# A change to a kernel

A Trainium2 kernel in raw Bass. Each change is traced through the code before it is run; then its result is given, and at the end why.

## The inputs

From the reference program:

~~~python
kernel_name = 'mk_metaformer_d1_conv_nchw384_r4_bbacc4'
~~~

The reference program's inputs, by name, type and shape:

~~~text
x: float32 [4, 96, 56, 56]
L0_conv_xl: float32 [1]
L0_conv_qkv_w: float32 [288, 96]
L0_conv_proj_w: float32 [96, 96]
L0_conv_proj_b: float32 [96]
L0_ffn_gate_w: float32 [96, 4]
L0_ffn_gate_b: float32 [4]
L0_ffn_w1: float32 [4, 96, 384]
L0_ffn_b1: float32 [4, 384]
L0_ffn_w2: float32 [4, 384, 96]
L0_ffn_b2: float32 [4, 96]
~~~

## The kernel

This version passes the check below. Parts that the changes do not touch are left out, as marked.

~~~python
from contextlib import ExitStack
import numpy as np
import concourse.bass as bass
from concourse import mybir
F32 = mybir.dt.float32
F16 = mybir.dt.float16
ALU = mybir.AluOpType
ACT = mybir.ActivationFunctionType
AX = mybir.AxisListType
B, C, H, W = 4, 96, 56, 56
SP = 8
G = H // SP
GP = G + 2
N = G * G
K9 = 3 * GP
PT = 2 * W
TU = SP * W // PT
UT = TU * PT
U = B * G
T = G * TU
IMG = H * W
TOK = B * IMG
HEADS = 8
HD = C // HEADS
E = 4
HID = 4 * C
CH = HID // 128
CB = C + 1
WS = 64.0
BANK = 512
ZONE = 32
NEG = -1.0e30
def constants():
    p = np.arange(128)
    cell = (p % W) // SP + 1
    col = np.arange(GP)
    near = np.where(np.abs(col[None] - cell[:, None]) <= 1, 0.0, NEG)
    e = np.arange(E)
    below = np.tile((e[None, :] < e[:, None]).reshape(1, E * E), (128, 1))
    rank = np.tile((e - 1.5)[None], (128, 1))
    table = np.concatenate([np.eye(128), np.tile(near, (1, 3)), below, rank], axis=1)
    inner = np.zeros((GP, GP))
    inner[1:-1, 1:-1] = 1.0
    row = np.tile(np.concatenate([inner.reshape(-1), np.zeros(9)]), (1, B))
    return table.astype(np.float32), row.astype(np.float32)
AW = GP * GP + 9
def build(nc, x, xtok, table, inner, wqkv, wproj, bproj, gate_w, gate_b, w1, b1, w2, b2, gates, out):
    with ExitStack() as ctx:
        def sb(name, shape, dt=F32):
            return ctx.enter_context(nc.sbuf_tensor(name, shape, dt))
        def sem(name):
            return ctx.enter_context(nc.semaphore(name))
# ... lines 53 to 63 left out
        wproj_sb = sb("wproj_sb", [CB, C])
        gate_hl = sb("gate_hl", [CB, 2 * E], F16)
        w1_hi = sb("w1_hi", [CB, E * HID], F16)
        w1_lo = sb("w1_lo", [CB, E * HID], F16)
        w2_hi = sb("w2_hi", [128, E * CH, C], F16)
        w2_lo = sb("w2_lo", [128, E * CH, C], F16)
        b2_sb = sb("b2_sb", [C, E])
        gate_st = sb("gate_st", [CB, E])
        xt = sb("xt", [PT, 2, T, CB])
        xm = xt[:, 1, :, 0:C]
        x16 = xt[:, 0, :, :].rearrange("p t c -> p (t c)").bitcast(F16)[:, 0:2 * T * C].rearrange(
            "p (t h c) -> p t h c", h=2, c=C)
        st = sb("st", [PT, T, 6])
        mom = sb("mom", [PT, 5, T])
        rstd = sb("rstd", [PT, T])
        minus_half = sb("minus_half", [PT, 1])
        sf = sb("sf", [C, GP * GP])
        sf16 = sb("sf16", [C, 2, GP * GP], F16)
        aff = sb("aff", [PT, T, K9])
        affs = sb("affs", [PT, 2, T])
        aff16 = sb("aff16", [PT, T, 3 * ZONE], F16)
        affT = sb("affT", [3 * ZONE, TOK], F16)
        sft = sb("sft", [CB, B * N])
        zeros = sb("zeros", [PT, CB])
        sftT = sb("sftT", [N, B, C])
        srec = sb("srec", [N, B])
        sfn = sb("sfn", [C, B, N])
        xnC = sb("xnC", [C, 2, IMG], F16)
        qk = xnC[0:HD, :, :].rearrange("p h n -> p (h n)").bitcast(F32)
        q = qk[:, 0:HEADS * B * N].rearrange("p (h n) -> p h n", h=HEADS)
        k = qk[:, HEADS * B * N:2 * HEADS * B * N].rearrange("p (h n) -> p h n", h=HEADS)
# ... lines 95 to 105 left out
        STAGED = 2 * E * (HID + CH * C)
        big = sb("big", [128, max(8 * CH * UT, STAGED + 2 * T * CB)], F16)
        w1_st = big[0:CB, 0:2 * E * HID].bitcast(F32)
        w2_st = big[:, 2 * E * HID:2 * E * HID + 2 * E * CH * C].bitcast(F32)
        prob = big[0:N, 0:2 * B * HEADS * N].bitcast(F32).rearrange("p (b h n) -> p b h n", b=B, h=HEADS)
        probT = big[0:N, 2 * B * HEADS * N:4 * B * HEADS * N].bitcast(F32).rearrange(
            "p (b h n) -> p b h n", b=B, h=HEADS)
        images = [xt[:, 0, :, :], xt[:, 1, :, :],
                  big[0:PT, STAGED:STAGED + 2 * T * CB].bitcast(F32).rearrange("p (t c) -> p t c", c=CB)]
        HW_ = CH * UT
        h32 = [big[:, 2 * i * HW_:2 * (i + 1) * HW_].bitcast(F32).rearrange("p (c n) -> p c n", c=CH)
               for i in range(2)]
        hh = [big[:, (4 + i) * HW_:(5 + i) * HW_].rearrange("p (c n) -> p c n", c=CH) for i in range(2)]
        hl = [big[:, (6 + i) * HW_:(7 + i) * HW_].rearrange("p (c n) -> p c n", c=CH) for i in range(2)]
        gb = [sb(f"gb{i}", [C, E, UT]) for i in range(3)]
        res = [sb(f"res{i}", [C, UT]) for i in range(3)]
        acc = [sb(f"acc{i}", [C, UT]) for i in range(2)]
        ps = ctx.enter_context(nc.psum_tensor("ps", [128, 8, BANK], F32))
        names = """consts_in xa_in0 xa_in1 xa_in2 xb_in0 xb_in1 xb_in2 xm_in0 xm_in1 init_done pool_init weights_ready weights_step zeros_step
            moments_ready rstd_ready xn_ready sf_ready xnC_done
            hi_ready lo_ready grid_step logits_done shifted exp_ready aff_ready aff_hi aff_lo sft_done sft_ready affT_done affT_ready
            attn_pe attn_dve attn_act attn_step so_hi so_lo norm1_step norm3_step
            side_done side_read x2_ready x2_hi x2_lo xhl_ready gate_shifted gate_exp gate_ready gT_copied gates_out
            z_done hh_ready h_ready hl_ready y_done y_read sum_done unit_in0 unit_in1 unit_in2
            out_stored0 out_stored1 out_stored2""".split()
        S = {n: sem(n) for n in names}
        N_CONST = 11
        N_POOL = 5
        CUT = 4
        def image(b):
            return images[b % 3]
        LOGITS, SUPER = (0, 1, 5, 6), 7
        def turn_order():
            for b in range(B + 1):
                if b < B:
                    for r in range(G):
                        yield "xn", b, r
                if b > 0:
                    for r in range(G):
                        yield "aff", b - 1, r
        turns = list(turn_order())
        def turn_bank(kind, b, r):
            return 2 + turns.index((kind, b, r)) % 3
        def turn_before(kind, b, r):
            n = turns.index((kind, b, r))
            return turns[n - 3] if n >= 3 else None
        block = ctx.enter_context(nc.Block())
        def rowcols(b, r):
            return bass.ds(b * IMG + r * UT, UT)
        SIDE, Y = 7, 6
        PIX, MEAN, SCALE, TURN, GATE, GT = 2, 9, 11, 13, 20, 26
        early = {PIX + r: ("pix", r) for r in range(G)} | {TURN + r: ("turn", r) for r in range(G)}
        early |= {GATE: ("gate", 0), GT: ("gT", 0)}
        SLOTS = G * E
# ... lines 160 to 166 left out
        def visit(b, kind, r):
            if isinstance(b, int) and b == -1:
                return alone.index((kind, r))
            if isinstance(b, int) and b == B - 1:
                return len(alone) + (B - 1) * len(order) + r
            return b * len(order) + (len(alone) + order.index((kind, r)))
        def banks_of(b):
            n = BANK // C
            return (2 * b, range(0, n)), (2 * b + 1, range(n, G))
        def buf(r):
            return r % 2 if r < G - 1 else 2
        def uses(b, r):
            return b * 3 + (r // 2 + 1) if r < G - 1 else b + 1
        @block.sync
        def _(sp):
            def load_phase1(b):
                for part, t0, t1 in (("a", 0, CUT * TU), ("b", CUT * TU, T)):
                    sp.dma_start(image(b)[:, t0:t1, 0:C], xtok[:, b, t0:t1, :]
                                 ).then_inc(S[f"x{part}_in{b % 3}"], 16)
            load_phase1(0)
            for dst, src in ((tab[:], table), (wqkv_sb[:], wqkv), (wproj_sb[0:C, :], wproj),
                             (wproj_sb[C:CB, :], bproj), (gate_st[0:C, :], gate_w), (gate_st[C:CB, :], gate_b)):
                sp.dma_start(dst, src).then_inc(S["consts_in"], 16)
            load_phase1(1)
            for dst, src in ((w1_st[0:C, :], w1), (w1_st[C:CB, :], b1), (w2_st, w2), (b2_sb[:], b2)):
                sp.dma_start(dst, src).then_inc(S["consts_in"], 16)
            sp.wait_ge(S["init_done"], 1)
            sp.dma_start(aoT[C:CB, :, :], inner.rearrange("o (b n) -> o b n", b=B)).then_inc(S["consts_in"], 16)
            load_phase1(2)
            for b in range(3, B):
                sp.wait_ge(S["sft_done"], b - 2)
                load_phase1(b)
            def load_unit(b, r, with_gates=True):
                k_ = buf(r)
                sp.dma_start(res[k_][:], x[:, rowcols(b, r)]).then_inc(S[f"unit_in{k_}"], 16)
                sp.dma_start(gb[k_][:], gates[:, rowcols(b, r)].unsqueeze(0).to_broadcast([C, E, UT])
                             ).then_inc(S[f"unit_in{k_}"], 16)
            def store_unit(b, r):
                k_ = buf(r)
                sp.wait_ge(S["sum_done"], b * SLOTS + ((r + 1) * E + 2))
                sp.dma_start(out[:, rowcols(b, r)], res[k_][:]).then_inc(S[f"out_stored{k_}"], 16)
                sp.wait_ge(S[f"out_stored{k_}"], uses(b, r) * 16)
            sp.wait_ge(S["gates_out"], 16)
            for r in (0, 1, G - 1):
                load_unit(0, r)
            with sp.Fori(0, B - 1) as b:
                for r in range(G):
                    store_unit(b, r)
                    if r < 4:
                        load_unit(b, r + 2)
                    else:
                        if r == 4:
                            sp.wait_ge(S["gates_out"], b * 16 + 32)
                        load_unit(b + 1, r - 4 if r < G - 1 else r)
            for r in range(G):
                store_unit(B - 1, r)
                if r < 4:
                    load_unit(B - 1, r + 2)
        @block.gpsimd
        def _(pool):
            pool.memset(minus_half[:], -0.5).then_inc(S["pool_init"], 1)
            pool.wait_ge(S["pool_init"], 1)
            def inverse_deviation(n):
                pool.wait_ge(S["moments_ready"], n + 1)
                pool.tensor_tensor(rstd[:], mom[:, 4, :], minus_half[:].to_broadcast([PT, T]),
                                   ALU.pow).then_inc(S["rstd_ready"], 1)
            inverse_deviation(0)
            for n, (what, value) in enumerate(((xt[:, :, :, C:CB], 1.0), (images[2][:, :, C:CB], 1.0),
                                               (xhl[C:CB, 0, :], 1.0), (xhl[C:CB, 1, :], 0.0))):
                pool.memset(what, value).then_inc(S["pool_init"], 1)
                pool.wait_ge(S["pool_init"], n + 2)
            for n in range(1, B + 1):
                inverse_deviation(n)
            def high_part(img, r):
                pool.wait_ge(S["x2_ready"], img * G + (r + 1))
                pool.tensor_tensor(x16[:, r * TU:(r + 1) * TU, 0, :], xm[:, r * TU:(r + 1) * TU, :],
                                   zeros[:, 0:C].unsqueeze(1).to_broadcast([PT, TU, C]), ALU.add
                                   ).then_inc(S["x2_hi"], 1)
                pool.wait_ge(S["x2_hi"], img * G + (r + 1))
            for r in range(G):
                high_part(0, r)
            def add_experts(b, last):
                for r in range(G):
                    for e in range(E):
                        if not last and r * E + e == MEAN:
                            inverse_deviation(b + (B + 1))
                        if not last and 0 <= r * E + e - SCALE - 1 < G:
                            high_part(b + 1, r * E + e - SCALE - 1)
                        n = b * SLOTS + (r * E + e)
                        pool.wait_ge(S["y_read"], n + 2)
                        pool.wait_ge(S["sum_done"], n + 2)
                        pool.tensor_tensor(res[buf(r)][:], res[buf(r)][:], acc[e % 2][:], ALU.add
                                           ).then_inc(S["sum_done"], 1)
            with pool.Fori(0, B - 1) as b:
                add_experts(b, False)
            add_experts(B - 1, True)
        @block.scalar
        def _(act):
            act.wait_ge(S["init_done"], 1)
            def channel_major(b):
                for r in range(G):
                    act.wait_ge(S["xnC_done"], b * G + r + 1)
                    act.copy(xnC[:, 0, r * UT:(r + 1) * UT], ps[0:C, turn_bank("xn", b, r), 0:UT]
                             ).then_inc(S["hi_ready"], 1)
            channel_major(0)
            for b in range(B):
                act.wait_ge(S["shifted"], b + 1)
                act.activation(aff[:], aff[:], ACT.Exp, scale=float(C) ** -0.5 / (SP * SP)).then_inc(S["exp_ready"], 1)
                if b + 1 < B:
                    channel_major(b + 1)
                act.wait_ge(S["aff_ready"], b + 1)
                for zone in (0, 2):
                    act.copy(aff16[:, :, zone * ZONE:zone * ZONE + K9], aff[:]).then_inc(S["aff_hi"], 1)
                for r in range(G):
                    act.wait_ge(S["affT_done"], b * G + r + 1)
                    act.copy(affT[:, rowcols(b, r)], ps[0:3 * ZONE, turn_bank("aff", b, r), 0:UT // 2].bitcast(F16)
                             ).then_inc(S["affT_ready"], 1)
            act.wait_ge(S["attn_pe"], 3)
            act.copy(k.rearrange("p (a h) n -> p a (h n)", h=2), ps[0:HD, 4:8, 0:2 * B * N]
                     ).then_inc(S["attn_act"], 1)
            act.wait_ge(S["attn_dve"], 5)
            act.activation(prob, prob, ACT.Exp, scale=float(HD) ** -0.5).then_inc(S["attn_act"], 1)
            for b in range(B):
                act.wait_ge(S["attn_pe"], 9 + b)
                for bank, rows in banks_of(b):
                    ins = act.copy(so[0:ZONE, b * G + rows[0]:b * G + rows[-1] + 1, :],
                                   ps[0:ZONE, bank, 0:len(rows) * C].rearrange("p (n c) -> p n c", c=C))
                ins.then_inc(S["so_hi"], 1)
                act.wait_ge(S["so_hi"], 2 * b + 1)
                act.copy(so[ZONE:2 * ZONE, b * G:(b + 1) * G, :], so[0:ZONE, b * G:(b + 1) * G, :]
                         ).then_inc(S["so_hi"], 1)
            def side(b, slot, img):
                r = slot - TURN
                if 0 <= r < G:
                    n = visit(b, "turn", r)
                    act.wait_ge(S["side_done"], n + 1)
                    act.copy(xhl[0:C, :, rowcols(img, r)],
                             ps[0:C, SIDE, 0:UT].bitcast(F16).rearrange("p (h n) -> p h n", h=2)
                             ).then_inc(S["side_read"], 1)
                if slot == GATE + 1:
                    act.wait_ge(S["gate_shifted"], img + 1)
                    act.activation(gl[:], gl[:], ACT.Exp, scale=1.0 / WS).then_inc(S["gate_exp"], 1)
                if slot == GT:
                    n = visit(b, "gT", 0)
                    act.wait_ge(S["side_done"], n + 1)
                    act.copy(gT[:], ps[0:T * E, SIDE, 0:PT]).then_inc(S["side_read"], 1)
                    act.wait_ge(S["side_read"], n + 1)
                    act.dma_start(gates[:, bass.ds(img * IMG, IMG)].rearrange("e (t p) -> t e p", p=PT),
                                  gT[:]).then_inc(S["gates_out"], 16)
            def hidden(i, e):
                z = ps[:, CH * (e % 2):CH * (e % 2) + CH, 0:UT]
                act.wait_ge(S["z_done"], i + 1)
                act.wait_ge(S["y_done"], i)
                act.activation(hh[e % 2], z, ACT.Gelu, scale=1.0 / WS).then_inc(S["hh_ready"], 1)
                act.activation(h32[e % 2], z, ACT.Gelu, scale=1.0 / WS).then_inc(S["h_ready"], 1)
            def load_image(img):
                for part, (t0, t1) in enumerate(((0, CUT * TU), (CUT * TU, T))):
                    act.dma_start(xm[:, t0:t1, :], xtok[:, bass.ds(img, 1), t0:t1, :].rearrange(
                        "p o t c -> p (o t) c")).then_inc(S[f"xm_in{part}"], 16)
# ... lines 326 to 329 left out
            act.wait_ge(S["z_done"], 1)
            act.activation(hh[0], ps[:, 0:CH, 0:UT], ACT.Gelu, scale=1.0 / WS).then_inc(S["hh_ready"], 1)
            act.activation(h32[0], ps[:, 0:CH, 0:UT], ACT.Gelu, scale=1.0 / WS).then_inc(S["h_ready"], 1)
            with act.Fori(0, B - 1) as b:
                act.wait_ge(S["x2_lo"], b * G + G)
# ... lines 335 to 341 left out
        def _(dve):
            class Steps:
                def __init__(self, name):
                    self.sem, self.base, self.n = S[name], 0, 0
                def image(self, b, per):
                    assert self.n in (0, per), self.n
                    self.base, self.n = b * per, 0
                def mark(self, ins):
                    ins.then_inc(self.sem, 1)
                    self.n += 1
                def settle(self):
                    dve.wait_ge(self.sem, self.base + self.n)
                def link(self, ins):
                    self.mark(ins)
                    self.settle()
            s = Steps("zeros_step")
            s.mark(dve.memset(sf[:], 0.0))
            s.mark(dve.memset(sf16[:], 0.0))
            s.mark(dve.memset(zeros[:], 0.0))
            s.mark(dve.memset(aff16[:], 0.0))
            s.mark(dve.memset(so[:], 0.0))
            for n, (name, start) in enumerate((("y_done", 1), ("y_read", 1), ("h_ready", 1), ("sum_done", 2))):
                dve.memset(asm[:, 0, n:n + 1], 0.0).then_inc(S[name], start)
            s.settle()
            dve.memset(aoT[:], 0.0).then_inc(S["init_done"], 1)
            def moments(s, eps):
                me, mo, qe, qo = (st[:, :, i] for i in (1, 4, 2, 5))
                s.mark(dve.tensor_tensor(mom[:, 1, :], me, mo, ALU.subtract))
                s.mark(dve.tensor_tensor(mom[:, 0, :], me, mo, ALU.add))
                s.link(dve.tensor_tensor(mom[:, 2, :], qe, qo, ALU.add))
                s.mark(dve.scalar_tensor_tensor(out=mom[:, 3, :], in0=mom[:, 1, :], scalar=0.25,
                                                in1=mom[:, 1, :], op0=ALU.mult, op1=ALU.mult))
                s.mark(dve.tensor_scalar(mom[:, 0, :], mom[:, 0, :], 0.5, None, ALU.mult))
                s.link(dve.tensor_scalar(mom[:, 2, :], mom[:, 2, :], 1.0 / C, eps, ALU.mult, ALU.add))
                dve.tensor_tensor(mom[:, 4, :], mom[:, 3, :], mom[:, 2, :], ALU.add).then_inc(
                    S["moments_ready"], 1)
            def per_token(v, t0, t1):
                return v[:, t0:t1].unsqueeze(2).to_broadcast([PT, t1 - t0, C])
            def centre(img, r0, r1):
                t0, t1 = r0 * TU, r1 * TU
                return dve.tensor_tensor(img[:, t0:t1, :], img[:, t0:t1, :], per_token(mom[:, 0, :], t0, t1),
                                         ALU.subtract)
            def scale(img, r, ready):
                t0, t1 = r * TU, (r + 1) * TU
                dve.tensor_tensor(img[:, t0:t1, :], img[:, t0:t1, :], per_token(rstd, t0, t1), ALU.mult
                                  ).then_inc(ready, 1)
            def split_weights():
                s = Steps("weights_step")
                dve.wait_ge(S["consts_in"], 16 * N_CONST)
                s.mark(dve.tensor_copy(ident16[:], ident))
                for hi, lo, src in ((gate_hl[:, 0:E], gate_hl[:, E:2 * E], gate_st[:]),
                                    (w1_hi[:], w1_lo[:], w1_st),
                                    (w2_hi[:].rearrange("p a c -> p (a c)"),
                                     w2_lo[:].rearrange("p a c -> p (a c)"), w2_st)):
                    s.link(dve.tensor_scalar(hi, src, WS, None, ALU.mult))
                    s.mark(dve.scalar_tensor_tensor(out=lo, in0=src, scalar=WS, in1=hi, op0=ALU.mult,
                                                    op1=ALU.subtract))
                s.settle()
                dve.tensor_scalar(b2_sb[:], b2_sb[:], WS, None, ALU.mult).then_inc(S["weights_ready"], 1)
                dve.wait_ge(S["weights_ready"], 1)
            s = Steps("norm1_step")
            def statistics(b):
                for part, t0, t1 in (("a", 0, CUT * TU), ("b", CUT * TU, T)):
                    dve.wait_ge(S[f"x{part}_in{b % 3}"], 16 * (b // 3 + 1))
                    for t in range(t0, t1):
                        ins = dve.bn_stats(st[:, t, :], image(b)[:, t, 0:C])
                s.link(ins)
                moments(s, 1e-6)
                dve.wait_ge(S["moments_ready"], b + 1)
                s.mark(centre(image(b)[:, :, 0:C], 0, G))
            def finish_norm(b):
                s.settle()
                dve.wait_ge(S["rstd_ready"], b + 1)
                for r in range(G):
                    scale(image(b)[:, :, 0:C], r, S["xn_ready"])
            def channels(b):
                grid = Steps("grid_step")
                grid.base = b
                for r in range(G):
                    z = ps[0:C, turn_bank("xn", b, r), 0:UT]
                    dve.wait_ge(S["hi_ready"], b * G + r + 1)
                    dve.tensor_tensor(xnC[:, 1, r * UT:(r + 1) * UT], z, xnC[:, 0, r * UT:(r + 1) * UT],
                                      ALU.subtract)
                    dve.tensor_reduce(sf[:, (r + 1) * GP + 1:(r + 1) * GP + 1 + G],
                                      z.rearrange("p (i j s) -> p j i s", i=SP, s=SP), AX.XY, ALU.add
                                      ).then_inc(S["lo_ready"], 1)
                dve.wait_ge(S["lo_ready"], b * G + G)
                inner_rows = slice(GP, GP * (G + 1))
                grid.link(dve.tensor_copy(sf16[:, 0, inner_rows], sf[:, inner_rows]))
                dve.tensor_tensor(sf16[:, 1, inner_rows], sf[:, inner_rows], sf16[:, 0, inner_rows], ALU.subtract
                                  ).then_inc(S["sf_ready"], 1)
            statistics(0)
            finish_norm(0)
            channels(0)
            for b in range(B):
                if b + 1 < B:
                    statistics(b + 1)
                if b == 0:
                    split_weights()
                dve.wait_ge(S["logits_done"], b + 1)
                if b > 0:
                    dve.wait_ge(S["aff_hi"], 2 * b)
                    dve.wait_ge(S["aff_lo"], b)
                for half in range(2):
                    for n, bank in enumerate(LOGITS):
                        t0, t1 = n * 2 * TU, min((n + 1) * 2 * TU, T)
                        tiles = aff[:, t0:t1, :]
                        z = ps[0:PT, bank, 0:(t1 - t0) * 2 * K9].rearrange("p (t h n) -> p t h n", h=2, n=K9)
                        s.mark(dve.tensor_tensor(
                            tiles, z[:, :, half, :],
                            near[0:PT, :].unsqueeze(1).to_broadcast([PT, t1 - t0, K9]) if half == 0 else tiles,
                            ALU.add))
                    s.settle()
                s.link(dve.tensor_reduce(affs[:, 0, :], aff[:], AX.X, ALU.max))
                dve.tensor_tensor(aff[:], aff[:], affs[:, 0, :].unsqueeze(2).to_broadcast([PT, T, K9]),
                                  ALU.subtract).then_inc(S["shifted"], 1)
                if b + 1 < B:
                    finish_norm(b + 1)
                dve.wait_ge(S["exp_ready"], b + 1)
                s.link(dve.tensor_reduce(affs[:, 1, :], aff[:], AX.X, ALU.add))
                s.link(dve.reciprocal(affs[:, 1, :], affs[:, 1, :]))
                dve.tensor_tensor(aff[:], aff[:], affs[:, 1, :].unsqueeze(2).to_broadcast([PT, T, K9]),
                                  ALU.mult).then_inc(S["aff_ready"], 1)
                if b + 1 < B:
                    channels(b + 1)
                dve.wait_ge(S["aff_ready"], b + 1)
                dve.wait_ge(S["aff_hi"], b * 2 + 1)
                dve.tensor_tensor(aff16[:, :, ZONE:ZONE + K9], aff[:], aff16[:, :, 0:K9],
                                  ALU.subtract).then_inc(S["aff_lo"], 1)
                dve.wait_ge(S["sft_done"], b + 1)
                dve.tensor_copy(sft[:, bass.ds(b * N, N)].rearrange("p (i j) -> p i j", j=G),
                                ps[0:CB, 7, 0:GP * GP].rearrange("p (i j) -> p i j", j=GP)[:, 1:G + 1, 1:G + 1]
                                ).then_inc(S["sft_ready"], 1)
            s = Steps("attn_step")
            def grid(bank, rows, cols, n):
                return ps[0:rows, bank, 0:n * cols].rearrange("p (b c) -> p b c", b=n)
            dve.wait_ge(S["attn_pe"], 1)
            sT = grid(0, N, CB, B)
            s.link(dve.tensor_scalar(srec[:], sT[:, :, C], 1e-12, None, ALU.add))
            s.link(dve.reciprocal(srec[:], srec[:]))
            dve.tensor_tensor(sftT[:], sT[:, :, 0:C], srec[:].unsqueeze(2).to_broadcast([N, B, C]),
                              ALU.mult).then_inc(S["attn_dve"], 1)
            dve.wait_ge(S["attn_pe"], 2)
            dve.tensor_copy(sfn[:], grid(1, C, N, B)).then_inc(S["attn_dve"], 1)
            dve.wait_ge(S["attn_pe"], 3)
            dve.tensor_copy(q.rearrange("p (a h) n -> p a (h n)", h=2), ps[0:HD, 0:4, 0:2 * B * N]
                            ).then_inc(S["attn_dve"], 1)
            dve.wait_ge(S["attn_pe"], 4)
            dve.tensor_copy(vT[:], grid(0, N, C, B)).then_inc(S["attn_dve"], 1)
            dve.wait_ge(S["attn_pe"], 5)
            sc = ps[0:N, 4:8, 0:HEADS * N].rearrange("p b (h n) -> p b h n", h=HEADS)
            def stat(i):
                return asm[:, i, :].rearrange("p (b h) -> p b h", b=B)
            s.link(dve.tensor_reduce(stat(0), sc, AX.X, ALU.max))
            dve.tensor_tensor(prob, sc, stat(0).unsqueeze(3).to_broadcast([N, B, HEADS, N]),
                              ALU.subtract).then_inc(S["attn_dve"], 1)
            dve.wait_ge(S["attn_act"], 2)
            s.link(dve.tensor_reduce(stat(1), prob, AX.X, ALU.add))
            s.link(dve.reciprocal(asm[:, 2, :], asm[:, 1, :]))
            dve.wait_ge(S["attn_pe"], 6)
# ... lines 502 to 504 left out
            dve.tensor_tensor(ao[:].rearrange("p b (h d) -> p (b h) d", h=HEADS),
                              ps[0:N, 4, 0:B * C].rearrange("p (g d) -> p g d", d=HD),
                              asm[:, 2, :].unsqueeze(2).to_broadcast([N, B * HEADS, HD]),
                              ALU.mult).then_inc(S["attn_dve"], 1)
            dve.wait_ge(S["attn_pe"], 8)
            for b in range(B):
# ... lines 511 to 514 left out
            for b in range(B):
                dve.wait_ge(S["so_hi"], 2 * b + 1)
                for bank, rows in banks_of(b):
                    units = slice(b * G + rows[0], b * G + rows[-1] + 1)
                    ins = dve.tensor_tensor(so[2 * ZONE:3 * ZONE, units, :],
                                            ps[0:ZONE, bank, 0:len(rows) * C].rearrange("p (n c) -> p n c", c=C),
                                            so[0:ZONE, units, :], ALU.subtract)
                ins.then_inc(S["so_lo"], 1)
            s = Steps("norm3_step")
            PER = 24
            def side_first(b, slot, img):
                r = slot - PIX
                if 0 <= r < G:
                    if r == 0:
                        s.image(img, PER)
                    if r in (0, CUT):
                        dve.wait_ge(S[f"xm_in{r // CUT}"], img * 16 + 16)
                    dve.wait_ge(S["side_done"], visit(b, "pix", r) + 1)
                    rows = xm[:, r * TU:(r + 1) * TU, :]
                    dve.tensor_tensor(rows, rows, ps[0:PT, SIDE, 0:TU * C].rearrange("p (t c) -> p t c", c=C),
                                      ALU.add).then_inc(S["side_read"], 1)
            def side_last(b, slot, img):
                r = slot - PIX
                if 0 <= r < G:
                    dve.wait_ge(S["side_read"], visit(b, "pix", r) + 1)
                    for t in range(r * TU, (r + 1) * TU):
                        ins = dve.bn_stats(st[:, t, :], xm[:, t, :])
                    if r == G - 1:
                        s.link(ins)
                if slot == MEAN:
                    moments(s, 1e-5)
                    dve.wait_ge(S["moments_ready"], img + (B + 1))
                for k_, (r0, r1) in enumerate(((0, 2), (2, 4), (4, G))):
                    if slot == MEAN + k_:
                        s.mark(centre(xm, r0, r1))
                r = slot - SCALE
                if 0 <= r < G:
                    if r == 0:
                        s.settle()
                        dve.wait_ge(S["rstd_ready"], img + (B + 1))
                    scale(xm, r, S["x2_ready"])
                r = slot - SCALE - 1
                if 0 <= r < G:
                    dve.wait_ge(S["x2_hi"], img * G + (r + 1))
                    dve.wait_ge(S["x2_ready"], img * G + (r + 1))
                    rows = slice(r * TU, (r + 1) * TU)
                    dve.tensor_tensor(x16[:, rows, 1, :], xm[:, rows, :], x16[:, rows, 0, :], ALU.subtract
                                      ).then_inc(S["x2_lo"], 1)
                if slot == GATE + 1:
# ... lines 564 to 572 left out
            def over_experts(v):
                return v.unsqueeze(2).to_broadcast([PT, T, E])
            def gate_logits(b, img):
                n = visit(b, "gate", 0)
                dve.wait_ge(S["side_done"], n + 1)
                dve.tensor_reduce(gl[:], ps[0:PT, SIDE, 0:2 * T * E].rearrange("p (t h e) -> p t e h", h=2, e=E),
                                  AX.X, ALU.add).then_inc(S["side_read"], 1)
                dve.wait_ge(S["side_read"], n + 1)
                s.link(dve.tensor_reduce(gs[:, 0, :], gl[:], AX.X, ALU.max))
                dve.tensor_tensor(gl[:], gl[:], over_experts(gs[:, 0, :]), ALU.subtract
                                  ).then_inc(S["gate_shifted"], 1)
            pair = gc[:].rearrange("p t (e j) -> p t e j", e=E)
            def gate_probabilities(img):
                dve.wait_ge(S["gate_exp"], img + 1)
                s.link(dve.tensor_reduce(gs[:, 1, :], gl[:], AX.X, ALU.add))
                s.link(dve.reciprocal(gs[:, 1, :], gs[:, 1, :]))
                s.link(dve.tensor_tensor(gl[:], gl[:], over_experts(gs[:, 1, :]), ALU.mult))
            def gate_pairs():
                s.link(dve.tensor_tensor(pair, gl[:].unsqueeze(2).to_broadcast([PT, T, E, E]),
                                         gl[:].unsqueeze(3).to_broadcast([PT, T, E, E]), ALU.is_ge))
                s.link(dve.tensor_tensor(gc[:], gc[:], below[0:PT, :].unsqueeze(1).to_broadcast([PT, T, E * E]),
                                         ALU.mult))
            def gate_ranks():
                s.mark(dve.tensor_reduce(ga[:, 0, :, :], pair, AX.X, ALU.add))
                s.link(dve.tensor_reduce(ga[:, 1, :, :], gc[:].rearrange("p t (e j) -> p t j e", e=E), AX.X,
                                         ALU.add))
                s.link(dve.tensor_tensor(ga[:, 0, :, :], ga[:, 0, :, :], ga[:, 1, :, :], ALU.subtract))
            def gate_chosen():
                s.link(dve.tensor_tensor(ga[:, 0, :, :], ga[:, 0, :, :],
                                         rankmax[0:PT, :].unsqueeze(1).to_broadcast([PT, T, E]), ALU.is_lt))
                s.link(dve.tensor_tensor(gl[:], gl[:], ga[:, 0, :, :], ALU.mult))
            def gate_weights():
                s.link(dve.tensor_reduce(gs[:, 2, :], gl[:], AX.X, ALU.add))
                s.link(dve.tensor_scalar(gs[:, 2, :], gs[:, 2, :], WS, WS * 1e-9, ALU.mult, ALU.add))
                s.link(dve.reciprocal(gs[:, 2, :], gs[:, 2, :]))
                dve.tensor_tensor(gl[:], gl[:], over_experts(gs[:, 2, :]), ALU.mult
                                  ).then_inc(S["gate_ready"], 1)
            def low_part(i, e):
                dve.wait_ge(S["h_ready"], i + 2)
                dve.tensor_tensor(hl[e % 2], h32[e % 2], hh[e % 2], ALU.subtract).then_inc(S["hl_ready"], 1)
            def residual(b, r):
                dve.wait_ge(S[f"unit_in{buf(r)}"], uses(b, r) * 32)
                dve.wait_ge(S["side_done"], visit(b, "res", r) + 1)
                dve.tensor_tensor(res[buf(r)][:], res[buf(r)][:], ps[0:C, SIDE, 0:UT], ALU.add
                                  ).then_inc(S["side_read"], 1)
            def weigh(i, r, e):
                dve.wait_ge(S["y_done"], i + 2)
                dve.wait_ge(S["sum_done"], i + 1)
                dve.scalar_tensor_tensor(out=acc[e % 2][:], in0=ps[0:C, Y, 0:UT], scalar=b2_sb[:, e:e + 1],
                                         in1=gb[buf(r)][:, e, :], op0=ALU.add, op1=ALU.mult
                                         ).then_inc(S["y_read"], 1)
            def experts(b, last):
# ... lines 625 to 642 left out
            with dve.Fori(0, B - 1) as b:
                experts(b, False)
            s.image(0, PER)
            experts(B - 1, True)
        @block.tensor
        def _(pe):
            pe.wait_ge(S["consts_in"], 16 * N_CONST)
            def free_bank(kind, b, r):
                before = turn_before(kind, b, r)
                if before is not None:
                    kind0, b0, r0 = before
                    pe.wait_ge(S["lo_ready" if kind0 == "xn" else "affT_ready"], b0 * G + r0 + 1)
            def channels(b):
                for r in range(G):
                    pe.wait_ge(S["xn_ready"], b * G + r + 1)
                    free_bank("xn", b, r)
                    for j in range(TU):
                        ins = pe.transpose(ps[0:C, turn_bank("xn", b, r), j * PT:(j + 1) * PT],
                                           image(b)[:, r * TU + j, 0:C], ident[0:PT, 0:PT])
                    ins.then_inc(S["xnC_done"], 1)
            def logits(b):
                pe.wait_ge(S["sf_ready"], b + 1)
                for r in range(G):
                    for j in range(TU):
                        t = r % 2 * TU + j
                        c0 = r * UT + j * PT
                        for half in range(2):
                            ins = pe.matmul(ps[0:PT, LOGITS[r // 2], t * 2 * K9:(t + 1) * 2 * K9],
                                            xnC[:, half, c0:c0 + PT], sf16[:, :, r * GP:r * GP + K9],
                                            start=(half == 0), stop=(half == 1))
                ins.then_inc(S["logits_done"], 1)
            channels(0)
            logits(0)
            for b in range(B):
                if b + 1 < B:
                    channels(b + 1)
                pe.wait_ge(S["aff_ready"], b + 1)
                pe.wait_ge(S["pool_init"], N_POOL)
# ... lines 681 to 785 left out
            def residual(b, r):
                pe.wait_ge(S["side_read"], visit(b, "res", r))
                pe.matmul(ps[0:C, SIDE, 0:UT], so[:, bass.ds(b * G + r, 1), :].rearrange("p o c -> p (o c)"),
                          affT[:, rowcols(b, r)], start=True, stop=True).then_inc(S["side_done"], 1)
            def first_layer(b, r, e):
                for c in range(CH):
                    w0 = e * HID + c * 128
                    for n, (ww, half) in enumerate(((w1_hi, 0), (w1_hi, 1), (w1_lo, 0))):
                        ins = pe.matmul(ps[:, CH * (e % 2) + c, 0:UT], ww[:, w0:w0 + 128],
                                        xhl[:, half, rowcols(b, r)], start=(n == 0), stop=(n == 2))
                ins.then_inc(S["z_done"], 1)
            def second_layer(i, e):
                y = ps[0:C, Y, 0:UT]
                pe.wait_ge(S["y_read"], i + 1)
                pe.wait_ge(S["hh_ready"], i + 1)
                for c in range(CH):
                    pe.matmul(y, w2_hi[:, e * CH + c, :], hh[e % 2][:, c, :], start=(c == 0), stop=False)
                    pe.matmul(y, w2_lo[:, e * CH + c, :], hh[e % 2][:, c, :], start=False, stop=False)
                pe.wait_ge(S["hl_ready"], i + 1)
                for c in range(CH):
                    ins = pe.matmul(y, w2_hi[:, e * CH + c, :], hl[e % 2][:, c, :], start=False,
                                    stop=(c == CH - 1))
                ins.then_inc(S["y_done"], 1)
# ... lines 809 to 829 left out
def kernel(x, L0_conv_xl, L0_conv_qkv_w, L0_conv_proj_w, L0_conv_proj_b, L0_ffn_gate_w, L0_ffn_gate_b, L0_ffn_w1,
# ... lines 831 to 833 left out
    def lay(a):
        return np.ascontiguousarray(np.asarray(a))
# ... lines 836 to 853 left out
    args = [nc.dram_tensor(n, a.shape, mybir.dt.from_np(a.dtype), kind="ExternalInput").ap()
            for n, a in arrays.items()]
    gates = nc.dram_tensor("gates", [E, TOK], F32, kind="Internal").ap()
    out = nc.dram_tensor("out", [C, TOK], F32, kind="ExternalOutput").ap()
# ... lines 858 to 861 left out
~~~

## The check

Each version is built for the chip and then run in the instruction-level simulator with its race detector on. The run must end, and the outputs must be finite and agree with the reference within bounds. A version can fail by a data race, a semaphore race, a deadlock, NaN or inf, wrong values, a read of memory that it has not written, or a refusal by the build. The simulator fills memory that was never written with NaN and refuses most reads of bytes that still belong to an earlier tile. The race detector takes semaphore waits and drains, with what follows from them, as order. Queue order serves between TensorE's matmuls and transposes, except in the row-tile case below; on another engine it does not order a compute instruction's write after an earlier compute instruction's read, whatever the distance. It also counts as data races, when nothing orders them, two engines on one PSUM bank and 32-partition quadrant, reads included; two matmuls from different row tiles of one tiling mode into one bank and quadrant; and two Pool instructions in which different Q7 cores both read or both write the same 16 partitions, the cores being counted from each operand's start partition. A wait on an engine's compute instruction covers its earlier compute instructions. Most reads of SBUF or PSUM bytes last written under another tensor's name are refused, padding included.

## Change 1, to the kernel above

~~~diff
--- before.py
+++ after.py
@@ -76,6 +76,7 @@
         st = sb("st", [PT, T, 6])
         mom = sb("mom", [PT, 5, T])
         rstd = sb("rstd", [PT, T])
+        shift = sb("shift", [PT, T])
         minus_half = sb("minus_half", [PT, 1])
         sf = sb("sf", [C, GP * GP])
         sf16 = sb("sf16", [C, 2, GP * GP], F16)
@@ -122,7 +123,7 @@
         acc = [sb(f"acc{i}", [C, UT]) for i in range(2)]
         ps = ctx.enter_context(nc.psum_tensor("ps", [128, 8, BANK], F32))
         names = """consts_in xa_in0 xa_in1 xa_in2 xb_in0 xb_in1 xb_in2 xm_in0 xm_in1 init_done pool_init weights_ready weights_step zeros_step
-            moments_ready rstd_ready xn_ready sf_ready xnC_done
+            moments_ready rstd_ready shift_ready xn_ready sf_ready xnC_done
             hi_ready lo_ready grid_step logits_done shifted exp_ready aff_ready aff_hi aff_lo sft_done sft_ready affT_done affT_ready
             attn_pe attn_dve attn_act attn_step so_hi so_lo norm1_step norm3_step
             side_done side_read x2_ready x2_hi x2_lo xhl_ready gate_shifted gate_exp gate_ready gT_copied gates_out
@@ -230,13 +231,20 @@
                 pool.wait_ge(S["moments_ready"], n + 1)
                 pool.tensor_tensor(rstd[:], mom[:, 4, :], minus_half[:].to_broadcast([PT, T]),
                                    ALU.pow).then_inc(S["rstd_ready"], 1)
+            def norm_shift(n):
+                pool.wait_ge(S["rstd_ready"], n + 1)
+                pool.tensor_tensor(shift[:], mom[:, 0, :], rstd[:], ALU.mult).then_inc(S["shift_ready"], 1)
+                pool.wait_ge(S["shift_ready"], n + 1)
             inverse_deviation(0)
+            norm_shift(0)
             for n, (what, value) in enumerate(((xt[:, :, :, C:CB], 1.0), (images[2][:, :, C:CB], 1.0),
                                                (xhl[C:CB, 0, :], 1.0), (xhl[C:CB, 1, :], 0.0))):
                 pool.memset(what, value).then_inc(S["pool_init"], 1)
                 pool.wait_ge(S["pool_init"], n + 2)
             for n in range(1, B + 1):
                 inverse_deviation(n)
+                if n < B:
+                    norm_shift(n)
             def high_part(img, r):
                 pool.wait_ge(S["x2_ready"], img * G + (r + 1))
                 pool.tensor_tensor(x16[:, r * TU:(r + 1) * TU, 0, :], xm[:, r * TU:(r + 1) * TU, :],
@@ -263,20 +271,41 @@
         @block.scalar
         def _(act):
             act.wait_ge(S["init_done"], 1)
-            def channel_major(b):
-                for r in range(G):
-                    act.wait_ge(S["xnC_done"], b * G + r + 1)
-                    act.copy(xnC[:, 0, r * UT:(r + 1) * UT], ps[0:C, turn_bank("xn", b, r), 0:UT]
-                             ).then_inc(S["hi_ready"], 1)
-            channel_major(0)
-            for b in range(B):
+            def normalise(b, r):
+                act.wait_ge(S["shift_ready"], b + 1)
+                act.wait_ge(S["rstd_ready"], b + 1)
+                for t in range(r * TU, (r + 1) * TU):
+                    tokens = image(b)[:, t, 0:C]
+                    ins = act.activation(tokens, tokens, ACT.Identity, bias=shift[:, t:t + 1],
+                                         scale=rstd[:, t:t + 1])
+                ins.then_inc(S["xn_ready"], 1)
+            def high_part(b, r):
+                act.wait_ge(S["xnC_done"], b * G + r + 1)
+                act.copy(xnC[:, 0, r * UT:(r + 1) * UT], ps[0:C, turn_bank("xn", b, r), 0:UT]
+                         ).then_inc(S["hi_ready"], 1)
+            for r in range(G):
+                normalise(0, r)
+                if r > 0:
+                    high_part(0, r - 1)
+            high_part(0, G - 1)
+            for r in range(G):
+                normalise(1, r)
+            for b in range(B):
+                if b + 1 < B:
+                    for r in range(3):
+                        high_part(b + 1, r)
                 act.wait_ge(S["shifted"], b + 1)
-                act.activation(aff[:], aff[:], ACT.Exp, scale=float(C) ** -0.5 / (SP * SP)).then_inc(S["exp_ready"], 1)
+                act.activation(aff[:], aff[:], ACT.Exp, scale=float(C) ** -0.5 / (SP * SP)
+                               ).then_inc(S["exp_ready"], 1)
                 if b + 1 < B:
-                    channel_major(b + 1)
+                    for r in range(3, G):
+                        high_part(b + 1, r)
                 act.wait_ge(S["aff_ready"], b + 1)
                 for zone in (0, 2):
                     act.copy(aff16[:, :, zone * ZONE:zone * ZONE + K9], aff[:]).then_inc(S["aff_hi"], 1)
+                if b + 2 < B:
+                    for r in range(G):
+                        normalise(b + 2, r)
                 for r in range(G):
                     act.wait_ge(S["affT_done"], b * G + r + 1)
                     act.copy(affT[:, rowcols(b, r)], ps[0:3 * ZONE, turn_bank("aff", b, r), 0:UT // 2].bitcast(F16)
@@ -371,7 +400,7 @@
                 s.link(dve.tensor_tensor(mom[:, 2, :], qe, qo, ALU.add))
                 s.mark(dve.scalar_tensor_tensor(out=mom[:, 3, :], in0=mom[:, 1, :], scalar=0.25,
                                                 in1=mom[:, 1, :], op0=ALU.mult, op1=ALU.mult))
-                s.mark(dve.tensor_scalar(mom[:, 0, :], mom[:, 0, :], 0.5, None, ALU.mult))
+                s.mark(dve.tensor_scalar(mom[:, 0, :], mom[:, 0, :], -0.5, None, ALU.mult))
                 s.link(dve.tensor_scalar(mom[:, 2, :], mom[:, 2, :], 1.0 / C, eps, ALU.mult, ALU.add))
                 dve.tensor_tensor(mom[:, 4, :], mom[:, 3, :], mom[:, 2, :], ALU.add).then_inc(
                     S["moments_ready"], 1)
@@ -380,7 +409,7 @@
             def centre(img, r0, r1):
                 t0, t1 = r0 * TU, r1 * TU
                 return dve.tensor_tensor(img[:, t0:t1, :], img[:, t0:t1, :], per_token(mom[:, 0, :], t0, t1),
-                                         ALU.subtract)
+                                         ALU.add)
             def scale(img, r, ready):
                 t0, t1 = r * TU, (r + 1) * TU
                 dve.tensor_tensor(img[:, t0:t1, :], img[:, t0:t1, :], per_token(rstd, t0, t1), ALU.mult
@@ -406,18 +435,12 @@
                     for t in range(t0, t1):
                         ins = dve.bn_stats(st[:, t, :], image(b)[:, t, 0:C])
                 s.link(ins)
+            def moments1(b):
+                if b > 0:
+                    dve.wait_ge(S["xn_ready"], b * G)
                 moments(s, 1e-6)
-                dve.wait_ge(S["moments_ready"], b + 1)
-                s.mark(centre(image(b)[:, :, 0:C], 0, G))
-            def finish_norm(b):
-                s.settle()
-                dve.wait_ge(S["rstd_ready"], b + 1)
-                for r in range(G):
-                    scale(image(b)[:, :, 0:C], r, S["xn_ready"])
-            def channels(b):
-                grid = Steps("grid_step")
-                grid.base = b
-                for r in range(G):
+            def channels(b, r0, r1):
+                for r in range(r0, r1):
                     z = ps[0:C, turn_bank("xn", b, r), 0:UT]
                     dve.wait_ge(S["hi_ready"], b * G + r + 1)
                     dve.tensor_tensor(xnC[:, 1, r * UT:(r + 1) * UT], z, xnC[:, 0, r * UT:(r + 1) * UT],
@@ -425,19 +448,23 @@
                     dve.tensor_reduce(sf[:, (r + 1) * GP + 1:(r + 1) * GP + 1 + G],
                                       z.rearrange("p (i j s) -> p j i s", i=SP, s=SP), AX.XY, ALU.add
                                       ).then_inc(S["lo_ready"], 1)
+            def cells(b):
+                grid = Steps("grid_step")
+                grid.base = b
                 dve.wait_ge(S["lo_ready"], b * G + G)
                 inner_rows = slice(GP, GP * (G + 1))
                 grid.link(dve.tensor_copy(sf16[:, 0, inner_rows], sf[:, inner_rows]))
                 dve.tensor_tensor(sf16[:, 1, inner_rows], sf[:, inner_rows], sf16[:, 0, inner_rows], ALU.subtract
                                   ).then_inc(S["sf_ready"], 1)
             statistics(0)
-            finish_norm(0)
-            channels(0)
-            for b in range(B):
-                if b + 1 < B:
-                    statistics(b + 1)
-                if b == 0:
-                    split_weights()
+            moments1(0)
+            dve.wait_ge(S["moments_ready"], 1)
+            statistics(1)
+            channels(0, 0, G)
+            cells(0)
+            moments1(1)
+            split_weights()
+            for b in range(B):
                 dve.wait_ge(S["logits_done"], b + 1)
                 if b > 0:
                     dve.wait_ge(S["aff_hi"], 2 * b)
@@ -456,18 +483,22 @@
                 dve.tensor_tensor(aff[:], aff[:], affs[:, 0, :].unsqueeze(2).to_broadcast([PT, T, K9]),
                                   ALU.subtract).then_inc(S["shifted"], 1)
                 if b + 1 < B:
-                    finish_norm(b + 1)
+                    channels(b + 1, 0, 3)
                 dve.wait_ge(S["exp_ready"], b + 1)
                 s.link(dve.tensor_reduce(affs[:, 1, :], aff[:], AX.X, ALU.add))
                 s.link(dve.reciprocal(affs[:, 1, :], affs[:, 1, :]))
                 dve.tensor_tensor(aff[:], aff[:], affs[:, 1, :].unsqueeze(2).to_broadcast([PT, T, K9]),
                                   ALU.mult).then_inc(S["aff_ready"], 1)
                 if b + 1 < B:
-                    channels(b + 1)
+                    channels(b + 1, 3, G)
+                    cells(b + 1)
                 dve.wait_ge(S["aff_ready"], b + 1)
                 dve.wait_ge(S["aff_hi"], b * 2 + 1)
                 dve.tensor_tensor(aff16[:, :, ZONE:ZONE + K9], aff[:], aff16[:, :, 0:K9],
                                   ALU.subtract).then_inc(S["aff_lo"], 1)
+                if b + 2 < B:
+                    statistics(b + 2)
+                    moments1(b + 2)
                 dve.wait_ge(S["sft_done"], b + 1)
                 dve.tensor_copy(sft[:, bass.ds(b * N, N)].rearrange("p (i j) -> p i j", j=G),
                                 ps[0:CB, 7, 0:GP * GP].rearrange("p (i j) -> p i j", j=GP)[:, 1:G + 1, 1:G + 1]
~~~

### Trace

1. The diff, hunk by hunk.
- `shift` [PT, T] F32 is added in SBUF, with semaphore `shift_ready`.
- Pool gains `norm_shift(n)`, called after `inverse_deviation(0)` and for n = 1..3.
- ACT gains `normalise(b, r)`: four Identity activations in place on `image(b)`, bias from `shift`, scale from `rstd`, incrementing `xn_ready`. `channel_major` becomes per-r `high_part`, three of them before the `shifted` wait, four after Exp. `normalise(b + 2, ...)` follows the `aff_hi` copies.
- DVE: the factor on `mom[:, 0]` becomes -0.5 and `centre` uses `ALU.add`. Phase-1 centring and scaling are dropped. `moments1` waits on `xn_ready`. `channels` is split 0..3 and 3..7, with `cells` separate. Statistics run two images ahead.

2. Values. `mom[:, 0]` is (me+mo)·(-0.5) = -mean. `shift = mom[:, 0] * rstd` is -mean·rstd. Identity gives x·rstd - mean·rstd, the normalised token. The variance term uses `mom[:, 1]` and the q sums, not `mom[:, 0]`. Norm 3 still centres on DVE and now adds -mean, which agrees. Both users of `moments` are therefore consistent.

3. Operand legality. The scale and bias are [112, 1] fp32 columns; the Trainium skill (ScalarE: Activation LUTs) allows per-partition pointers for both. Pool's new multiply reads and writes SBUF only, all operands starting at partition 0, so core k keeps the same partitions as in the pow before it. `shift` costs 112 bytes per partition.

4. First writes. Could ACT read `shift` or `rstd` early? `normalise(0, 0)` waits `shift_ready` ≥ 1 and `rstd_ready` ≥ 1. Pool raises `rstd_ready` after `moments_ready` ≥ 1, then itself waits `rstd_ready` ≥ 1 before the multiply. `mom[:, 0]` was settled by the `s.link` on `mom[:, 2]`, ahead of the `moments_ready` instruction. The DMA data reaches ACT through DVE's `x{part}_in` waits and that same chain. DVE's bn_stats reads of the image also precede ACT's in-place write by it.

5. Reuse of `mom`, `rstd`, `shift`. Can image 1's values overwrite image 0's under ACT? `moments1(1)` first waits `xn_ready` ≥ 7, which is ACT's last activation of image 0. Only then come `moments_ready` = 2, the pow and the multiply. For image 2 the wait is 14, for image 3 it is 21. Pool's read of `mom[:, 0]` precedes `shift_ready`, which ACT waited for, so `xn_ready` covers it too. Pool's read of `rstd` in `norm_shift` precedes the next pow by `pool.wait_ge(S["shift_ready"], n + 1)`. For norm 3, `moments_ready` reaches 5 only after DVE waited `exp_ready` ≥ 4, which ACT issues after `normalise(3, ...)`. No overwrite is left open.

6. `st` on DVE. `statistics(1)` rewrites `st` after `moments1(0)`; the reads were settled inside `moments`, and `dve.wait_ge(S["moments_ready"], 1)` follows. `statistics(2)` comes after `moments1(1)`, whose st reads were settled by its own first link, and `statistics(3)` likewise after `moments1(2)`. DVE's read of `mom[:, 2:4]` into `mom[:, 4]` is behind the `xn_ready` wait before the next moments. The removed `s.settle()` in `finish_norm` guarded only the centring, which is gone in phase 1.

7. Start-up progress. ACT runs `normalise(0, 0)`, `normalise(0, 1)`, `high_part(0, 0)`, and so on. PE transposes r = 0, 1, 2 freely; r = 3 needs `lo_ready` ≥ 1. DVE has `statistics(1)` in front, needing only DMA that SP issued with no wait on compute, then `channels(0, 0, 7)`. `hi_ready` reaches 7 from `high_part(0, 6)`, and `normalise(1, 0)` stands after it. `moments1(1)` stands after `cells(0)`, needs `xn_ready` ≥ 7, already given, and releases Pool. Pool's memsets between do not wait on this. `split_weights` needs `consts_in` 176, which PE also needed.

8. Trip b = 0. ACT does `high_part(1, 0..2)` on turns 7, 8, 9. PE's banks for those need `lo_ready` 5, 6, 7, given by `channels(0)`. DVE waits `logits_done` ≥ 1, which PE raises before `channels(1)`. DVE raises `shifted`, then `channels(1, 0, 3)` needs `hi_ready` 8, 9, 10, already given; `lo_ready` reaches 10, so PE fills r = 3, 4, 5. ACT raises `exp_ready` before `high_part(1, 3)`. DVE raises `aff_ready`, then takes r = 3 to 6, which frees the bank of turn 10 for r = 6. ACT's `aff_hi` follows; DVE's `aff_lo`, `statistics(2)` and `moments1(2)` (14 is already reached) follow. ACT's `normalise(2, ...)` waits for exactly that and nothing in DVE's stretch needs the later affT copies. The loop of waits does not close.

9. Can `high_part(1, 0)` overwrite `xnC[:, 0]` while PE still reads it in `logits(0)`? The `shifted` wait that used to precede it has moved. It waits `xnC_done` ≥ 8, whose transposes follow `logits(0)` on PE, and MATMULs complete in program order (the Trainium skill, TensorE: Matmul & The Clock Gate). For b = 1, `logits(1)` is in omitted lines, but `channels(2)` at r = 3 needs `lo_ready` ≥ 15, which DVE gives only after `logits_done` ≥ 2. Since the original also had that order and ended, `logits(1)` must precede `channels(2)`. The half-1 write and the `sf` reductions sit behind DVE's own `logits_done` wait, which also implies `sf_ready` and so the end of the earlier `cells` reads.

10. Middle and last trips. At b = 1, turn 21 (image 2, r = 0) needs turn 18, aff 0 r = 4, copied by ACT in trip 0. `statistics(3)` waits `xa_in0` ≥ 32; SP issues that load at `sft_done` ≥ 1, reached in trip 0. That load overwrites image 0 after PE's reads, which followed ACT's writes through `xn_ready`. `moments1(3)` waits 21, given by `normalise(2, ...)` in trip 0. At b = 2, `high_part(3, ...)` uses tokens normalised in trip 1, and no `normalise` is issued. At b = 3 both the high parts and the statistics are skipped. `xn_ready` ends at 28, matching PE's last wait.

11. PSUM. ACT's early high parts read banks 2 to 4; DVE reads logits in 0, 1, 5, 6. DVE reads a turn bank only after `hi_ready`, and PE refills only after `lo_ready`. No same-bank overlap appears.

12. Counts. `shift_ready` has only Pool as incrementer; `xn_ready` moved wholly from DVE to ACT. `grid_step` still rises once per image with base b. Norm 3 issues the same marks, so the `PER` assertion is untouched, and its `moments_ready` and `rstd_ready` offsets stay B + 1.

13. Weighing. Omitted lines hide the PE loop body and the phase-2 load wait; the verdict rests on the printed chains. The riskiest new access is ACT's read of `shift` and `rstd` against Pool's next write, closed by `dve.wait_ge(S["xn_ready"], b * G)`; next is the early `xnC` write, closed by the `xnC_done` wait. No fault was found, so the forecast is that the version passes.

Verdict before the run: it passes the check (chance of passing: 89 in 100).

### Result

The version passed the check.

## Why change 1 passed

A near version deadlocked:

~~~text
DeadlockException: Deadlock detected!
simulate(): machine quiescent with 28 timeline(s) still parked — deadlock:
  core 0 I-1387: parked on SemWait { wait: SyncWait { sync_type: semaphore, id: 117, ant_name: Some("xn_ready"), wait_mode: sem_ge_imm, wait_value: Some(7), wait_reg: None }, receive_overhead_ns: 7 }
  core 0 I-248: parked on SemWait { wait: SyncWait { sync_type: semaphore, id: 114, ant_name: Some("moments_ready"), wait_mode: sem_ge_imm, wait_value: Some(2), wait_reg: None }, receive_overhead_ns: 35 }
[cut]
~~~

From that version to this one:

~~~diff
--- before.py
+++ after.py
@@ -436,4 +436,5 @@
                         ins = dve.bn_stats(st[:, t, :], image(b)[:, t, 0:C])
                 s.link(ins)
+            def moments1(b):
                 if b > 0:
                     dve.wait_ge(S["xn_ready"], b * G)
@@ -457,7 +458,10 @@
                                   ).then_inc(S["sf_ready"], 1)
             statistics(0)
+            moments1(0)
+            dve.wait_ge(S["moments_ready"], 1)
             statistics(1)
             channels(0, 0, G)
             cells(0)
+            moments1(1)
             split_weights()
             for b in range(B):
@@ -495,4 +499,5 @@
                 if b + 2 < B:
                     statistics(b + 2)
+                    moments1(b + 2)
                 dve.wait_ge(S["sft_done"], b + 1)
                 dve.tensor_copy(sft[:, bass.ds(b * N, N)].rearrange("p (i j) -> p i j", j=G),
~~~

The easiest place to break is the start-up order on DVE. `moments1(1)` waits `xn_ready` ≥ 7, so that `rstd` and `shift` do not change under image 0's normalisation. That wait is safe only after DVE has freed turn banks. Here `channels(0, 0, G)` and `cells(0)` come before `moments1(1)`. By then `hi_ready` has reached 7, and on ACT `high_part(0, 6)` follows every `normalise(0, r)`, so 7 is already given.

In the near version the same wait sat inside `statistics(1)`, ahead of `channels(0, 0, G)`. ACT issues `normalise(0, 4)`, then `high_part(0, 3)`, which waits `xnC_done` ≥ 4. PE's fourth group needs `lo_ready` ≥ 1 through `free_bank`, and only `channels(0, 0, G)` gives it. `xn_ready` therefore stops at 5. The message shows one instruction parked on `xn_ready` for 7, which by the code is DVE's, and one on `moments_ready` for 2, which is Pool's `inverse_deviation(1)`. The rule comes from the code: an in-order queue must not wait on work that needs its own later instructions.

The trace in hindsight. The forecast was right. Step 7 decided it: it places `channels(0, 0, 7)` ahead of `moments1(1)` and finds 7 "already given". Step 5 shows what that wait protects, and step 8 carries the progress argument into the first trip. Step 9 rests partly on the left-out PE loop body, but its order also follows from printed waits: turn 24 needs `lo_ready` ≥ 15, which DVE gives only after `logits_done` ≥ 2. The pass settles for the checker the doubts left in step 13 about the hidden PE loop and the phase-2 load wait; it settles nothing about the chip.

To carry over. When statistics are moved an image ahead and gain a wait that protects a shared buffer, count how far the awaited engine can get before the waiting engine's later bank releases, and place the wait after those releases.
